# A change to a kernel

A Trainium2 kernel in raw Bass. Each change is traced through the code before it is run; then its result is given, and at the end why.

## The inputs

From the reference program:

~~~python
kernel_name = 'mk_gnn_resnorm_d2_gnn_r8_2f79fb'
~~~

The reference program's inputs, by name, type and shape:

~~~text
x: float32 [6250, 96]
src: int32 [106250]
dst: int32 [106250]
edge_attr_96: float32 [106250, 96]
L0_gnn_W_pre: float32 [96, 96]
L0_gnn_b_pre: float32 [96]
L0_gnn_W1: float32 [96, 96]
L0_gnn_b1: float32 [96]
L0_gnn_W2: float32 [96, 96]
L0_gnn_b2: float32 [96]
L1_gnn_W_lin: float32 [96, 96]
L1_gnn_b_lin: float32 [96]
L1_gnn_W_root: float32 [96, 96]
L1_gnn_b_root: float32 [96]
~~~

## The kernel

This version passes the check below.

~~~python
from contextlib import ExitStack
import concourse.bass as bass
from concourse import mybir
F32 = mybir.dt.float32
I32 = mybir.dt.int32
ALU = mybir.AluOpType
ACT = mybir.ActivationFunctionType
AX = mybir.AxisListType
P = 128
N_NODES, D = 6250, 96
N_EDGES = 106250
EPS = 1e-5
ROWS = 128
UT = 5
GU = 3
BODY_TILES = N_EDGES // ROWS
REM = N_EDGES - BODY_TILES * ROWS
UNITS = BODY_TILES // UT
TAILS = [ROWS] * (BODY_TILES - UNITS * UT) + [REM]
ALL_UNITS = UNITS + 1
COLS = BODY_TILES + 1
GROUPS = UNITS // GU + 1
GT = GU * UT
LAST_COL = (GROUPS - 1) * GT
WIN = 128
WINDOWS = -(-N_NODES // WIN)
GS, ES, MS = 8, 4, 6
EARLY = 6
EARLY_TILES = EARLY * UT
CT = 4
CN = CT * P
NT = -(-N_NODES // P)
NP = NT * P
CHUNKS = -(-NT // CT)
REST = N_NODES - (NT - 1) * P
BATCHES = -(-EARLY_TILES // CT)
XT_AT = (0, 1, 4, 8, CHUNKS)
SLACK = 700
PHASES = (10, 8)
LATER = 2
assert REM > 0 and NT == (CHUNKS - 1) * CT + 1 and UT * D <= 512 and EARLY <= GS
def needed(c):
    edges = -(-N_EDGES * CN * (c + 1) // N_NODES) + SLACK
    return min(-(-edges // (ROWS * GT)), GROUPS)
def group_of(u):
    return min(u // GU, GROUPS - 1)
def first_unit(g):
    return g * GU
def last_unit(g):
    return UNITS if g == GROUPS - 1 else g * GU + GU - 1
def sizes(u):
    return [ROWS] * UT if u < UNITS else TAILS
def schedule(phases):
    after = [[] for _ in range(ALL_UNITS)]
    rest = []
    added = [min(last_unit(g) + LATER, ALL_UNITS) for g in range(GROUPS)]
    for g in range(GROUPS):
        if added[g] < ALL_UNITS:
            after[added[g]].append(("add", g))
        else:
            rest.append(("add", g))
    for c in range(CHUNKS):
        start = added[needed(c) - 1]
        for p in range(phases):
            if start + p < ALL_UNITS and needed(c) < GROUPS - 1:
                after[start + p].append((p, c))
            elif c < CHUNKS - 2:
                rest.append((p, c))
    ends = [("add", GROUPS - 2)] * (("add", GROUPS - 2) in rest)
    ends += [x for x in rest if x[0] != "add"]
    head = ends + [(p, CHUNKS - 2) for p in range(0)]
    two = []
    for p in range(phases):
        two.append((p, CHUNKS - 2))
    one = [(p, CHUNKS - 1) for p in range(phases)]
    last = [("add", GROUPS - 1)] if ("add", GROUPS - 1) in rest else []
    body = two[:2] + last
    for p in range(phases):
        body += two[p + 2:p + 3] + one[p:p + 1]
    return after, head + body
def build(nc, x, xT_in, src, dst, first, edge, edge_tail, W_pre, b_pre, W1, b1, W2, b2,
          WlinT, b_lin, WrootT, b_root, out):
    with ExitStack() as ctx:
        def sb(name, shape, dt=F32):
            return ctx.enter_context(nc.sbuf_tensor(name, shape, dt))
        def sem(name):
            return ctx.enter_context(nc.semaphore(name))
        def sems(name):
            return [sem(name + "_r0"), sem(name + "_r1")]
        table = [nc.dram_tensor("table_h", (NP, D), F32).ap(),
                 nc.dram_tensor("table_t", (NP, D), F32).ap()]
        xT = sb("xT", [D + 1, NP])
        sumT = sb("sumT", [D + 1, NP + WIN])
        x2 = sb("x2", [P, NT, D])
        root = sb("root", [P, NT, D])
        dinv = sb("dinv", [P, NT])
        srcs = sb("srcs", [P, COLS], I32)
        dsts = sb("dsts", [P, COLS], I32)
        base = sb("base", [P, GROUPS], I32)
        rel = sb("rel", [P, COLS])
        taken = sb("taken", [P, GROUPS])
        ident = sb("ident", [P, P])
        iota = sb("iota", [P, WIN])
        win_start = sb("win_start", [P, WINDOWS])
        w_pre = sb("w_pre", [D + 1, D])
        w1 = sb("w1", [D, D])
        b1c = sb("b1c", [D, 1])
        w2 = sb("w2", [D + 1, D])
        w_lin = sb("w_lin", [D + 1, D])
        w_root = sb("w_root", [D + 1, D])
        gath = sb("gath", [P, GS * UT, D])
        edg = sb("edg", [P, ES, UT, D])
        msg = sb("msg", [P, MS, UT, D + 1])
        onehot = sb("onehot", [P, MS, UT, WIN])
        colsT = sb("colsT", [D + 1, 2, CN])
        xc = sb("xc", [P, 2, CT, D])
        y1 = sb("y1", [D + 1, 2, CN])
        y2 = sb("y2", [P, 2, CT, D])
        z = sb("z", [P, 2, CT, D])
        x2c = sb("x2c", [P, 2, CT, D])
        x2T = sb("x2T", [D + 1, 2, CN])
        ship = sb("ship", [P, 2, CT, D])
        bns = sb("bns", [P, 2, CT, 6])
        mean = sb("mean", [P, 2, CT])
        gap = sb("gap", [P, 2, CT])
        gap_sq = sb("gap_sq", [P, 2, CT])
        spread = sb("spread", [P, 2, 2, CT])
        inv = sb("inv", [P, 2, 2, CT])
        slot_idx = sb("slot_idx", [P, UT], I32)
        dst_f = sb("dst_f", [P, UT])
        extent = sb("extent", [P, 6])
        worst = sb("worst", [1, 1])
        flag = sb("flag", [1, 1], I32)
        def bank(name, shape):
            return ctx.enter_context(nc.psum_tensor(name, shape, F32))
        segs = bank("segs", [P, 2, 512])
        bank_a, bank_b, bank_c = (bank(f"bank_{q}", [P, 512]) for q in "abc")
        bank_d = bank("bank_d", [P, 512])
        edg_ps = bank("edg_ps", [P, 2, 512])
        seg = segs[:, :, 0:WIN]
        area_a = (bank_a, segs[:, 0, WIN:2 * WIN])
        area_b = (bank_b, segs[:, 1, WIN:WIN + P])
        area_c = (bank_c, bank_d[:, 0:P])
        iota_ps = bank_d[:, 512 - WIN:512]
        s_pad = sem("s_pad")
        s_ones = sem("s_ones")
        s_init = sem("s_init")
        s_identz = sem("s_identz")
        s_const = sem("s_const")
        s_zero = sem("s_zero")
        s_xT = [sem(f"s_xT{q}") for q in range(4)]
        s_wpre = sem("s_wpre")
        s_src_early = sem("s_src_early")
        s_src = sem("s_src")
        s_dst = sem("s_dst")
        s_w = sem("s_w")
        s_rel = sem("s_rel")
        s_ext = sem("s_ext")
        s_extT = sem("s_extT")
        s_flag = sem("s_flag")
        s_hmm = sem("s_hmm")
        s_h = sem("s_h")
        s_tab = sems("s_tab")
        s_xrows = [sem(f"s_xrows{b}") for b in range(BATCHES)]
        s_xrows_turned = sem("s_xrows_turned")
        s_xrows_kept = sem("s_xrows_kept")
        s_gath = [[sem(f"s_gath{r}_{s}") for s in range(GS)] for r in range(2)]
        s_edge = [sem(f"s_edge{s}") for s in range(ES)]
        s_edge_ps = sem("s_edge_ps")
        s_msg = sem("s_msg")
        s_oh = sems("s_oh")
        s_seg = sems("s_seg")
        s_add = sems("s_add")
        s_cleared = sems("s_cleared")
        s_go = sem("s_go")
        s_lidx = sems("s_lidx")
        s_lgath = sems("s_lgath")
        s_ledge = sem("s_ledge")
        s_lmsg = sem("s_lmsg")
        s_ldst = sems("s_ldst")
        s_lrel = sems("s_lrel")
        s_loh = sems("s_loh")
        s_lseg = sems("s_lseg")
        s_ladd = sems("s_ladd")
        s_xc = [sem(f"s_xc{s}") for s in range(2)]
        s_x1 = sem("s_x1")
        s_y1mm = sem("s_y1mm")
        s_x1n = sem("s_x1n")
        s_y1 = sem("s_y1")
        s_y2mm = sem("s_y2mm")
        s_y2 = sem("s_y2")
        s_zx = sem("s_zx")
        s_z = sem("s_z")
        s_x2 = sem("s_x2")
        s_x2t = sem("s_x2t")
        s_x2T = sem("s_x2T")
        s_tmm = sem("s_tmm")
        s_rmm = sem("s_rmm")
        s_root = sem("s_root")
        s_t = sem("s_t")
        s_agg = sem("s_agg")
        s_aggn = sem("s_aggn")
        s_f1 = sem("s_f1")
        s_f2 = sem("s_f2")
        s_f3 = sem("s_f3")
        s_y = sem("s_y")
        s_out = [sem(f"s_out{s}") for s in range(2)]
        s_stat = sems("s_stat")
        s_mean = sems("s_mean")
        s_var = sems("s_var")
        s_sqrt = sems("s_sqrt")
        s_inv = sems("s_inv")
        s_shipped = [sem(f"s_shipped{s}") for s in range(2)]
        plans = [schedule(n) for n in PHASES]
        def go_round(r, unit, add, step):
            after, rest = plans[r]
            def follow(items):
                for what, i in items:
                    if what == "add":
                        add(i)
                    else:
                        step(what, i, i, i % 2, 1 if i == CHUNKS - 1 else CT)
            for u in range(ALL_UNITS):
                unit(u)
                follow(after[u])
            follow(rest)
        def again(r, step):
            for c in range(CHUNKS):
                n = CHUNKS + c
                for p in range(PHASES[r]):
                    step(p, n, c, n % 2, 1 if c == CHUNKS - 1 else CT)
        def nodes_of(c, tiles=CT):
            return slice(c * CN, c * CN + tiles * P)
        def tiles_of(c, tiles=CT):
            return slice(c * CT, c * CT + tiles)
        def flat(a):
            return a.rearrange("p t d -> p (t d)")
        def rows_of(tab, c, tiles):
            return tab[c * CN:c * CN + tiles * P, :].rearrange("(t p) d -> p t d", p=P)
        def by_tile(bank, tiles, d=D):
            return bank[:, 0:tiles * d].rearrange("p (t d) -> p t d", d=d)
        def per_node(v, tiles):
            return v.unsqueeze(2).to_broadcast([P, tiles, D])
        def gathers_before(r, u):
            from_unit = EARLY if r == 0 else 0
            return sum(16 * len(sizes(v)) for v in range(from_unit, u + 1) if v % GS == u % GS)
        def edges_landed(u):
            return sum(16 * (1 if v < UNITS else len(TAILS)) for v in range(u + 1) if v % ES == u % ES)
        def batch(b):
            return range(b * CT, min((b + 1) * CT, EARLY_TILES))
        def slot_tiles(u):
            s = u % GS
            return slice(s * UT, s * UT + len(sizes(u)))
        def left_flag(eng):
            eng.wait_ge(s_flag, 1)
            reg = eng.alloc_register("left_flag")
            eng.reg_load(reg, flag[0:1, 0:1])
            return reg
        block = ctx.enter_context(nc.Block())
        @block.sync
        def _(sp):
            sp.dma_start(w_pre[0:D, :], W_pre).then_inc(s_wpre, 16)
            for q in range(4):
                cols = slice(XT_AT[q] * CN, min(XT_AT[q + 1] * CN, N_NODES))
                sp.dma_start(xT[0:D, cols], xT_in[:, cols]).then_inc(s_xT[q], 16)
            sp.wait_ge(s_pad, 1)
            sp.dma_start(dsts[0:ROWS, 0:COLS - 1], dst[0]).then_inc(s_dst, 16)
            sp.dma_start(base[:], first.partition_broadcast(P)).then_inc(s_dst, 16)
            sp.dma_start(dsts[0:REM, COLS - 1:COLS], dst[1]).then_inc(s_dst, 16)
            sp.dma_start(srcs[0:ROWS, EARLY_TILES:COLS - 1], src[0][:, EARLY_TILES:]).then_inc(s_src, 16)
            sp.dma_start(srcs[0:REM, COLS - 1:COLS], src[1]).then_inc(s_src, 16)
            def store_h(c, tiles):
                sp.wait_ge(s_h, c + 1)
                sp.dma_start(rows_of(table[0], c, tiles), root[:, tiles_of(c, tiles), :]
                             ).then_inc(s_tab[0], 16)
            def load_edges(u):
                s = u % ES
                if u < UNITS:
                    sp.dma_start(edg[0:ROWS, s].rearrange("p j d -> p (j d)"),
                                 edge[u * ROWS:(u + 1) * ROWS, :]).then_inc(s_edge[s], 16)
                else:
                    for j, k in enumerate(TAILS):
                        sp.dma_start(edg[0:k, s, j, :], edge_tail[j * ROWS:j * ROWS + k, :]
                                     ).then_inc(s_edge[s], 16)
            for c in range(CHUNKS):
                store_h(c, CT if c < CHUNKS - 1 else 1)
            for u in range(ES):
                load_edges(u)
            for dst_tile, src_ap in ((w1[:], W1), (b1c[:], b1),
                                     (w2[0:D, :], W2), (w2[D:D + 1, :], b2),
                                     (w_lin[0:D, :], WlinT), (w_lin[D:D + 1, :], b_lin),
                                     (w_root[0:D, :], WrootT), (w_root[D:D + 1, :], b_root)):
                sp.dma_start(dst_tile, src_ap).then_inc(s_w, 16)
            def unit_0(u):
                if u + ES < ALL_UNITS:
                    sp.wait_ge(s_edge_ps, u + 1)
                    load_edges(u + ES)
            def step_0(p, n, c, s, tiles):
                if p == 0:
                    if n >= 2:
                        sp.wait_ge(s_zx, n - 1)
                    if tiles == CT:
                        sp.dma_start(xc[:, s], rows_of(x, c, CT)).then_inc(s_xc[s], 16)
                    else:
                        sp.dma_start(xc[0:REST, s, 0, :], x[N_NODES - REST:N_NODES, :]
                                     ).then_inc(s_xc[s], 16)
                if p == 9:
                    sp.wait_ge(s_t, n + 1)
                    sp.dma_start(rows_of(table[1], c, tiles), ship[:, s, 0:tiles, :]
                                 ).then_inc(s_shipped[s], 16)
            def step_1(p, n, c, s, tiles):
                if p == 7:
                    sp.wait_ge(s_y, n + 1)
                    if tiles == CT:
                        sp.dma_start(rows_of(out, c, CT), ship[:, s]).then_inc(s_out[s], 16)
                    else:
                        sp.dma_start(out[N_NODES - REST:N_NODES, :], ship[0:REST, s, 0, :]
                                     ).then_inc(s_out[s], 16)
            def nothing(i):
                pass
            flag_reg = left_flag(sp)
            go_round(0, unit_0, nothing, step_0)
            go_round(1, nothing, nothing, step_1)
            with sp.If_ne(flag_reg, 0):
                with sp.Fori(0, UNITS) as g:
                    sp.wait_ge(s_lmsg, g + 1)
                    sp.dma_start(edg[0:ROWS, 0].rearrange("p j d -> p (j d)"),
                                 edge[bass.ds(g * ROWS, ROWS), :]).then_inc(s_ledge, 16)
                sp.wait_ge(s_lmsg, UNITS + 1)
                for j, k in enumerate(TAILS):
                    sp.dma_start(edg[0:k, 0, j, :], edge_tail[j * ROWS:j * ROWS + k, :]
                                 ).then_inc(s_ledge, 16)
                again(0, step_0)
                again(1, step_1)
                for s in range(2):
                    sp.wait_ge(s_out[s], 16 * CHUNKS)
            sp.wait_ge(s_out[0], 16 * (CHUNKS // 2 + 1))
            sp.wait_ge(s_out[1], 16 * (CHUNKS // 2))
        @block.gpsimd
        def _(pool):
            pool.iota(iota[:], [[1, WIN]], base=0, channel_multiplier=0,
                      allow_small_or_imprecise_dtypes=True)
            pool.memset(ident[:], 0.0).then_inc(s_identz, 1)
            pool.wait_ge(s_identz, 1)
            pool.affine_select(out=ident[:], in_=ident[:], compare_op=ALU.not_equal, fill=1.0, base=0,
                               pattern=[[-1, P]], channel_multiplier=1).then_inc(s_const, 1)
            pool.wait_ge(s_src_early, 16)
            for t in range(EARLY_TILES):
                pool.indirect_dma_start(
                    gath[0:ROWS, t, :], None, x,
                    bass.IndirectOffsetOnAxis(ap=srcs[0:ROWS, t:t + 1], axis=0)
                ).then_inc(s_xrows[t // CT], 16)
            pool.iota(win_start[:], [[WIN, WINDOWS]], base=0, channel_multiplier=0,
                      allow_small_or_imprecise_dtypes=True).then_inc(s_const, 1)
            pool.wait_ge(s_src, 16 * 2)
            pool.wait_ge(s_tab[0], 16 * CHUNKS)
            def gather(r, u):
                if r == 0:
                    if u >= GS:
                        pool.wait_ge(s_msg, u - GS + 1)
                elif u >= GS:
                    pool.wait_ge(s_seg[1], group_of(u - GS) + 1)
                for j, k in enumerate(sizes(u)):
                    t = u * UT + j
                    pool.indirect_dma_start(
                        gath[0:k, u % GS * UT + j, :], None, table[r],
                        bass.IndirectOffsetOnAxis(ap=srcs[0:k, t:t + 1], axis=0)
                    ).then_inc(s_gath[r][u % GS], 16)
            for u in range(EARLY, ALL_UNITS):
                gather(0, u)
            pool.wait_ge(s_msg, ALL_UNITS)
            for s in range(2):
                pool.wait_ge(s_shipped[s], 16 * len(range(s, CHUNKS, 2)))
            for u in range(ALL_UNITS):
                gather(1, u)
            flag_reg = left_flag(pool)
            with pool.If_ne(flag_reg, 0):
                for r in range(2):
                    if r == 1:
                        for s in range(2):
                            pool.wait_ge(s_shipped[s], 16 * CHUNKS)
                    with pool.Fori(0, UNITS) as g:
                        pool.wait_ge(s_lidx[r], g + 1)
                        pool.sem_inc(s_go, 1)
                        for j in range(UT):
                            pool.indirect_dma_start(
                                gath[0:ROWS, j, :], None, table[r],
                                bass.IndirectOffsetOnAxis(ap=slot_idx[0:ROWS, j:j + 1], axis=0)
                            ).then_inc(s_lgath[r], 16)
                    pool.wait_ge(s_lidx[r], UNITS + 1)
                    for j, k in enumerate(TAILS):
                        pool.indirect_dma_start(
                            gath[0:k, j, :], None, table[r],
                            bass.IndirectOffsetOnAxis(ap=slot_idx[0:k, j:j + 1], axis=0)
                        ).then_inc(s_lgath[r], 16)
        @block.scalar
        def _(act):
            act.dma_start(srcs[0:ROWS, 0:EARLY_TILES], src[0][:, 0:EARLY_TILES]).then_inc(s_src_early, 16)
            act.dma_start(w_pre[D:D + 1, :], b_pre).then_inc(s_wpre, 16)
            for c in range(CHUNKS):
                tiles = CT if c < CHUNKS - 1 else 1
                act.wait_ge(s_hmm, c + 1)
                act.activation(flat(root[:, tiles_of(c, tiles), :]), (bank_b, bank_c)[c % 2][:, 0:tiles * D],
                               ACT.Gelu).then_inc(s_h, 1)
            act.wait_ge(s_init, 1)
            for b in range(BATCHES + 1):
                if b < BATCHES:
                    act.wait_ge(s_xrows_turned, b + 1)
                    cols = slice(0, len(batch(b)) * P)
                    act.copy(x2T[0:D, b % 2, cols], bank_a[0:D, cols]).then_inc(s_xrows_kept, 1)
                if b > 0:
                    c = CHUNKS + b - 1
                    act.wait_ge(s_hmm, c + 1)
                    tiles = batch(b - 1)
                    act.activation(flat(gath[:, tiles.start:tiles.stop, :]),
                                   (bank_b, bank_c)[c % 2][:, 0:len(tiles) * D], ACT.Gelu
                                   ).then_inc(s_h, 1)
            def unit_0(u):
                s = u % ES
                act.wait_ge(s_edge[s], edges_landed(u))
                if u >= 2:
                    act.wait_ge(s_msg, u - 1)
                if u < UNITS:
                    act.copy(edg_ps[0:ROWS, u % 2, 0:UT * D], edg[0:ROWS, s].rearrange("p j d -> p (j d)")
                             ).then_inc(s_edge_ps, 1)
                else:
                    for j, k in enumerate(TAILS):
                        last = act.copy(edg_ps[0:k, u % 2, j * D:(j + 1) * D], edg[0:k, s, j, :])
                    last.then_inc(s_edge_ps, 1)
            def step_0(p, n, c, s, tiles):
                if p == 2:
                    act.wait_ge(s_y1mm, n + 1)
                    act.activation(y1[0:D, s, 0:tiles * P], area_a[tiles == 1][0:D, 0:tiles * P], ACT.Gelu,
                                   bias=b1c[:, 0:1]).then_inc(s_y1, 1)
                if p == 4:
                    act.wait_ge(s_y2mm, n + 1)
                    act.activation(flat(y2[:, s, 0:tiles]), area_b[tiles == 1][:, 0:tiles * D], ACT.Gelu
                                   ).then_inc(s_y2, 1)
                    act.wait_ge(s_var[0], n + 1)
                    act.activation(spread[:, s, :, 0:tiles], spread[:, s, :, 0:tiles], ACT.Sqrt
                                   ).then_inc(s_sqrt[0], 1)
                if p == 7:
                    act.wait_ge(s_x2t, n + 1)
                    act.copy(x2T[0:D, s, 0:tiles * P], area_a[tiles == 1][0:D, 0:tiles * P]).then_inc(s_x2T, 1)
                if p == 9:
                    act.copy(flat(x2[:, tiles_of(c, tiles), :]), flat(x2c[:, s, 0:tiles]))
                    act.wait_ge(s_rmm, n + 1)
                    act.copy(flat(root[:, tiles_of(c, tiles), :]), area_c[tiles == 1][:, 0:tiles * D]
                             ).then_inc(s_root, 1)
            def step_1(p, n, c, s, tiles):
                if p == 4:
                    act.wait_ge(s_var[1], n + 1)
                    act.activation(spread[:, s, 0, 0:tiles], spread[:, s, 0, 0:tiles], ACT.Sqrt
                                   ).then_inc(s_sqrt[1], 1)
            def nothing(i):
                pass
            flag_reg = left_flag(act)
            act.wait_ge(s_w, 8 * 16)
            act.wait_ge(s_tab[0], 16 * CHUNKS)
            go_round(0, unit_0, nothing, step_0)
            go_round(1, nothing, nothing, step_1)
            with act.If_ne(flag_reg, 0):
                for r in range(2):
                    with act.Fori(0, UNITS) as g:
                        act.wait_ge(s_ladd[r], g * WINDOWS + 1)
                        act.copy(slot_idx[0:ROWS, :], srcs[0:ROWS, bass.ds(g * UT, UT)]
                                 ).then_inc(s_lidx[r], 1)
                    act.wait_ge(s_ladd[r], UNITS * WINDOWS + 1)
                    act.copy(slot_idx[0:ROWS, 0:len(TAILS)], srcs[0:ROWS, UNITS * UT:COLS]
                             ).then_inc(s_lidx[r], 1)
                    again(r, (step_0, step_1)[r])
        def general_dve(dve, r, rows):
            dve.memset(sumT[:], 0.0).then_inc(s_cleared[r], 1)
            dve.wait_ge(s_cleared[r], 1)
            if r == 0:
                dve.wait_ge(s_const, 2)
                dve.sem_inc(s_lmsg, 1)
            dve.sem_inc(s_ladd[r], 1)
            def general_unit(g, ks):
                k, tiles = ROWS, len(ks)
                dve.wait_ge(s_ladd[r], g * WINDOWS + 1)
                dve.tensor_copy(dst_f[0:k, 0:tiles], dsts[0:k, bass.ds(g * UT, tiles)]).then_inc(s_ldst[r], 1)
                if r == 0:
                    dve.wait_ge(s_lgath[0], g * (16 * UT) + 16 * tiles)
                    dve.wait_ge(s_ledge, g * 16 + 16 * (tiles if ks is TAILS else 1))
                    if ks is TAILS:
                        for j, rows_j in enumerate(ks):
                            last = dve.tensor_tensor(msg[0:rows_j, 0, j, 0:D], gath[0:rows_j, j, :],
                                                     edg[0:rows_j, 0, j, :], ALU.mult)
                        last.then_inc(s_lmsg, 1)
                    else:
                        dve.tensor_tensor(msg[0:k, 0, 0:tiles, 0:D], gath[0:k, 0:tiles],
                                          edg[0:k, 0, 0:tiles], ALU.mult).then_inc(s_lmsg, 1)
                with dve.Fori(0, WINDOWS) as w:
                    dve.wait_ge(s_ldst[r], g + 1)
                    dve.wait_ge(s_ladd[r], g * WINDOWS + w + 1)
                    dve.tensor_scalar(rel[0:k, 0:tiles], dst_f[0:k, 0:tiles],
                                      win_start[0:k, bass.ds(w, 1)], None, ALU.subtract
                                      ).then_inc(s_lrel[r], 1)
                    dve.wait_ge(s_lrel[r], g * WINDOWS + w + 1)
                    dve.tensor_tensor(
                        onehot[0:k, 0, 0:tiles],
                        iota_ps[0:k].unsqueeze(1).to_broadcast([k, tiles, WIN]),
                        rel[0:k, 0:tiles].unsqueeze(2).to_broadcast([k, tiles, WIN]),
                        ALU.is_equal).then_inc(s_loh[r], 1)
                    dve.wait_ge(s_lseg[r], g * WINDOWS + w + 1)
                    dve.tensor_tensor(sumT[0:rows, bass.ds(w * WIN, WIN)],
                                      sumT[0:rows, bass.ds(w * WIN, WIN)],
                                      seg[0:rows, 0, :], ALU.add).then_inc(s_ladd[r], 1)
            with dve.Fori(0, UNITS) as g:
                general_unit(g, sizes(0))
            general_unit(UNITS, TAILS)
            dve.wait_ge(s_ladd[r], ALL_UNITS * WINDOWS + 1)
        def mean_and_var(dve, r, n, s, tiles, ready):
            dve.wait_ge(ready, n + 1)
            for t in range(tiles):
                last = dve.bn_stats(bns[:, s, t, :], z[:, s, t, :])
            last.then_inc(s_stat[r], 1)
            dve.wait_ge(s_stat[r], n + 1)
            even, dev_even, odd, dev_odd = (bns[:, s, 0:tiles, q] for q in (1, 2, 4, 5))
            m, g, q, v = mean[:, s, 0:tiles], gap[:, s, 0:tiles], gap_sq[:, s, 0:tiles], \
                spread[:, s, 0, 0:tiles]
            dve.tensor_tensor(m, even, odd, ALU.add)
            dve.tensor_tensor(g, even, odd, ALU.subtract)
            dve.tensor_tensor(v, dev_even, dev_odd, ALU.add).then_inc(s_mean[r], 1)
            dve.wait_ge(s_mean[r], n * 2 + 1)
            dve.tensor_scalar(m, m, 0.5, None, ALU.mult)
            dve.scalar_tensor_tensor(out=q, in0=g, scalar=0.25, in1=g, op0=ALU.mult, op1=ALU.mult)
            dve.tensor_scalar(v, v, 1.0 / D, EPS, ALU.mult, ALU.add).then_inc(s_mean[r], 1)
            dve.wait_ge(s_mean[r], n * 2 + 2)
            dve.tensor_tensor(v, v, q, ALU.add).then_inc(s_var[r], 1)
        def normalise(dve, s, tiles, to):
            for t in range(tiles):
                last = dve.tensor_scalar(to[:, s, t, :], z[:, s, t, :], mean[:, s, t:t + 1],
                                         inv[:, s, 0, t:t + 1], ALU.subtract, ALU.mult)
            return last
        def node_stage_0(dve, p, n, c, s, tiles):
            if p == 0:
                if n < CHUNKS:
                    dve.wait_ge(s_add[0], needed(c))
                if n >= 2:
                    dve.wait_ge(s_x1n, n - 1)
                dve.tensor_tensor(colsT[:, s, 0:tiles * P], sumT[:, nodes_of(c, tiles)],
                                  xT[:, nodes_of(c, tiles)], ALU.add).then_inc(s_x1, 1)
                dve.wait_ge(s_x1, n + 1)
                dve.memset(sumT[:, nodes_of(c, tiles)], 0.0).then_inc(s_zero, 1)
            if p == 3:
                dve.wait_ge(s_x1n, n + 1)
                dve.wait_ge(s_xc[s], n // 2 * 16 + 16)
                turned = by_tile(area_c[tiles == 1], tiles, D + 1)
                dve.tensor_scalar(spread[:, s, 1, 0:tiles], turned[:, :, D], -1.0, 1.0,
                                  ALU.add, ALU.max)
                dve.tensor_tensor(z[:, s, 0:tiles], xc[:, s, 0:tiles], turned[:, :, 0:D], ALU.add
                                  ).then_inc(s_zx, 1)
            if p == 4:
                dve.wait_ge(s_zx, n + 1)
                dve.wait_ge(s_y2, n + 1)
                dve.tensor_tensor(z[:, s, 0:tiles], z[:, s, 0:tiles], y2[:, s, 0:tiles], ALU.add
                                  ).then_inc(s_z, 1)
                mean_and_var(dve, 0, n, s, tiles, s_z)
            if p == 5:
                dve.wait_ge(s_sqrt[0], n + 1)
                dve.reciprocal(inv[:, s, :, 0:tiles], spread[:, s, :, 0:tiles]).then_inc(s_inv[0], 1)
                dve.wait_ge(s_inv[0], n + 1)
                if n >= 2:
                    dve.wait_ge(s_root, n - 1)
                normalise(dve, s, tiles, x2c).then_inc(s_x2, 1)
                dve.tensor_copy(dinv[:, tiles_of(c, tiles)], inv[:, s, 1, 0:tiles])
            if p == 9:
                dve.wait_ge(s_tmm, n + 1)
                if n >= 2:
                    dve.wait_ge(s_shipped[s], n // 2 * 16)
                dve.tensor_tensor(ship[:, s, 0:tiles], by_tile(area_b[tiles == 1], tiles),
                                  per_node(inv[:, s, 1, 0:tiles], tiles), ALU.mult).then_inc(s_t, 1)
        def node_stage_1(dve, p, n, c, s, tiles):
            if p == 0:
                if n < CHUNKS:
                    dve.wait_ge(s_add[1], needed(c))
                if n >= 2:
                    dve.wait_ge(s_aggn, n - 1)
                dve.tensor_copy(colsT[0:D, s, 0:tiles * P], sumT[0:D, nodes_of(c, tiles)]
                                ).then_inc(s_agg, 1)
            if p == 2:
                dve.wait_ge(s_aggn, n + 1)
                dve.tensor_tensor(z[:, s, 0:tiles], by_tile(area_b[tiles == 1], tiles),
                                  per_node(dinv[:, tiles_of(c, tiles)], tiles), ALU.mult
                                  ).then_inc(s_f1, 1)
                dve.wait_ge(s_f1, n + 1)
                dve.tensor_tensor(z[:, s, 0:tiles], z[:, s, 0:tiles], root[:, tiles_of(c, tiles), :],
                                  ALU.add).then_inc(s_f2, 1)
                dve.wait_ge(s_f2, n + 1)
                dve.scalar_tensor_tensor(out=flat(z[:, s, 0:tiles]), in0=flat(z[:, s, 0:tiles]),
                                         scalar=0.0, in1=flat(x2[:, tiles_of(c, tiles), :]),
                                         op0=ALU.max, op1=ALU.add).then_inc(s_f3, 1)
                mean_and_var(dve, 1, n, s, tiles, s_f3)
            if p == 5:
                dve.wait_ge(s_sqrt[1], n + 1)
                dve.reciprocal(inv[:, s, 0, 0:tiles], spread[:, s, 0, 0:tiles]).then_inc(s_inv[1], 1)
                if n == 0:
                    for q in range(2):
                        dve.wait_ge(s_shipped[q], 16 * len(range(q, CHUNKS, 2)))
                if n >= 2:
                    dve.wait_ge(s_out[s], n // 2 * 16)
                dve.wait_ge(s_inv[1], n + 1)
                normalise(dve, s, tiles, ship).then_inc(s_y, 1)
        @block.vector
        def _(dve):
            dve.memset(srcs[:, COLS - 1:COLS], 0)
            dve.memset(dsts[:, COLS - 1:COLS], N_NODES - 1)
            dve.memset(xT[:, N_NODES:NP], 0.0).then_inc(s_pad, 1)
            dve.wait_ge(s_pad, 1)
            for q in range(4):
                dve.memset(xT[D:D + 1, XT_AT[q] * CN:min(XT_AT[q + 1] * CN, NP)], 1.0).then_inc(s_ones, 1)
            dve.wait_ge(s_const, 1)
            dve.tensor_copy(iota_ps, iota[:])
            dve.memset(msg[:, :, :, D:D + 1], 1.0)
            dve.memset(y1[D:D + 1, :, :], 1.0)
            dve.memset(x2T[D:D + 1, :, :], 1.0).then_inc(s_init, 1)
            taken_at = [0] + [needed(c) for c in range(CHUNKS)]
            for c in range(CHUNKS):
                if taken_at[c + 1] > taken_at[c]:
                    dve.memset(taken[:, taken_at[c]:taken_at[c + 1]], float(CN * c))
            dve.memset(sumT[:], 0.0).then_inc(s_zero, 1)
            dve.wait_ge(s_dst, 3 * 16)
            dve.memset(rel[:], 0.0).then_inc(s_rel, 1)
            dve.wait_ge(s_rel, 1)
            dve.tensor_tensor(
                rel[0:ROWS, 0:LAST_COL].rearrange("p (g j) -> p g j", j=GT),
                dsts[0:ROWS, 0:LAST_COL].rearrange("p (g j) -> p g j", j=GT),
                base[0:ROWS, 0:GROUPS - 1].unsqueeze(2).to_broadcast([ROWS, GROUPS - 1, GT]),
                ALU.subtract)
            dve.tensor_tensor(
                rel[0:ROWS, LAST_COL:COLS - 1], dsts[0:ROWS, LAST_COL:COLS - 1],
                base[0:ROWS, GROUPS - 1:GROUPS].to_broadcast([ROWS, COLS - 1 - LAST_COL]), ALU.subtract)
            dve.tensor_tensor(rel[0:REM, COLS - 1:COLS], dsts[0:REM, COLS - 1:COLS],
                              base[0:REM, GROUPS - 1:GROUPS], ALU.subtract)
            dve.tensor_tensor(taken[:], taken[:], base[:], ALU.subtract).then_inc(s_rel, 1)
            dve.wait_ge(s_rel, 2)
            dve.tensor_reduce(extent[:, 0:1], rel[:], AX.X, ALU.max)
            dve.tensor_reduce(extent[:, 1:2], rel[:], AX.X, ALU.min)
            dve.tensor_reduce(extent[:, 5:6], taken[:], AX.X, ALU.max).then_inc(s_ext, 1)
            dve.wait_ge(s_ext, 1)
            dve.tensor_scalar(extent[:, 3:4], extent[:, 0:1], -float(WIN - 1), None, ALU.add)
            dve.tensor_scalar(extent[:, 4:5], extent[:, 1:2], -1.0, None, ALU.mult).then_inc(s_ext, 1)
            dve.wait_ge(s_extT, 1)
            dve.tensor_reduce(worst[:], bank_a[0:1, 0:3 * P], AX.X, ALU.max).then_inc(s_ext, 1)
            dve.wait_ge(s_ext, 3)
            dve.tensor_scalar(flag[:], worst[:], 0.0, None, ALU.is_gt).then_inc(s_flag, 1)
            flag_reg = left_flag(dve)
            dve.wait_ge(s_zero, 1)
            dve.wait_ge(s_init, 1)
            for r in range(2):
                rows = (D + 1, D)[r]
                def unit(u, r=r):
                    s = u % MS
                    if u >= MS:
                        dve.wait_ge(s_seg[r], group_of(u - MS) + 1)
                    if u < UNITS:
                        dve.tensor_tensor(
                            onehot[0:ROWS, s], iota_ps[0:ROWS].unsqueeze(1).to_broadcast([ROWS, UT, WIN]),
                            rel[0:ROWS, u * UT:(u + 1) * UT].unsqueeze(2).to_broadcast([ROWS, UT, WIN]),
                            ALU.is_equal).then_inc(s_oh[r], 1)
                    else:
                        for j, k in enumerate(TAILS):
                            t = u * UT + j
                            last = dve.tensor_tensor(onehot[0:k, s, j, :], iota_ps[0:k, :],
                                                     rel[0:k, t:t + 1].to_broadcast([k, WIN]), ALU.is_equal)
                        last.then_inc(s_oh[r], 1)
                    if r == 1:
                        return
                    dve.wait_ge(s_edge_ps, u + 1)
                    if u < EARLY:
                        dve.wait_ge(s_h, CHUNKS - (-(u + 1) * UT // CT))
                    else:
                        dve.wait_ge(s_gath[0][u % GS], gathers_before(0, u))
                    if u < UNITS:
                        dve.tensor_tensor(
                            msg[0:ROWS, s, :, 0:D], gath[0:ROWS, slot_tiles(u), :],
                            edg_ps[0:ROWS, u % 2, 0:UT * D].rearrange("p (j d) -> p j d", d=D),
                            ALU.mult).then_inc(s_msg, 1)
                    else:
                        for j, k in enumerate(TAILS):
                            last = dve.tensor_tensor(msg[0:k, s, j, 0:D], gath[0:k, u % GS * UT + j, :],
                                                     edg_ps[0:k, u % 2, j * D:(j + 1) * D], ALU.mult)
                        last.then_inc(s_msg, 1)
                def add(g, r=r, rows=rows):
                    b = dve.value_load(base[0:1, g:g + 1], min_val=0, max_val=N_NODES - 1)
                    dve.wait_ge(s_seg[r], g + 1)
                    if g > 0:
                        dve.wait_ge(s_add[r], g)
                    dve.tensor_tensor(sumT[0:rows, bass.ds(b, WIN)], sumT[0:rows, bass.ds(b, WIN)],
                                      seg[0:rows, g % 2, :], ALU.add).then_inc(s_add[r], 1)
                def step(p, n, c, s, tiles, r=r):
                    (node_stage_0, node_stage_1)[r](dve, p, n, c, s, tiles)
                if r == 1:
                    dve.wait_ge(s_root, CHUNKS)
                    dve.wait_ge(s_zero, CHUNKS + 1)
                go_round(r, unit, add, step)
            with dve.If_ne(flag_reg, 0):
                for r in range(2):
                    def step_again(p, n, c, s, tiles, r=r):
                        (node_stage_0, node_stage_1)[r](dve, p, n, c, s, tiles)
                    general_dve(dve, r, (D + 1, D)[r])
                    again(r, step_again)
                    if r == 0:
                        dve.wait_ge(s_root, 2 * CHUNKS)
                        dve.wait_ge(s_zero, 2 * CHUNKS + 1)
        @block.tensor
        def _(pe):
            pe.wait_ge(s_wpre, 32)
            def product(bank, left_T, w, tiles):
                for t in range(tiles):
                    last = pe.matmul(bank[:, t * D:(t + 1) * D], left_T[:, t * P:(t + 1) * P], w[:],
                                     start=True, stop=True)
                return last
            for c in range(CHUNKS):
                tiles = CT if c < CHUNKS - 1 else 1
                if c in XT_AT:
                    pe.wait_ge(s_xT[XT_AT.index(c)], 16)
                    pe.wait_ge(s_ones, XT_AT.index(c) + 1)
                if c >= 2:
                    pe.wait_ge(s_h, c - 1)
                product((bank_b, bank_c)[c % 2], xT[:, c * CN:c * CN + tiles * P], w_pre, tiles
                        ).then_inc(s_hmm, 1)
            pe.wait_ge(s_const, 1)
            for b in range(BATCHES + 1):
                if b < BATCHES:
                    pe.wait_ge(s_xrows[b], 16 * len(batch(b)))
                    if b > 0:
                        pe.wait_ge(s_xrows_kept, b)
                    for t, tile in enumerate(batch(b)):
                        last = pe.transpose(bank_a[0:D, t * P:t * P + ROWS], gath[0:ROWS, tile, :],
                                            ident[0:ROWS, 0:ROWS])
                    last.then_inc(s_xrows_turned, 1)
                if b > 0:
                    c = CHUNKS + b - 1
                    pe.wait_ge(s_h, c - 1)
                    pe.wait_ge(s_xrows_kept, b)
                    product((bank_b, bank_c)[c % 2], x2T[:, (b - 1) % 2], w_pre, len(batch(b - 1))
                            ).then_inc(s_hmm, 1)
            pe.wait_ge(s_ext, 2)
            for q in range(3):
                last = pe.transpose(bank_a[0:1, q * P:(q + 1) * P], extent[:, 3 + q:4 + q], ident[:])
            last.then_inc(s_extT, 1)
            flag_reg = left_flag(pe)
            pe.wait_ge(s_w, 8 * 16)
            pe.wait_ge(s_init, 1)
            def freed(sem, n, tiles):
                before = n if tiles == CT else n - 1
                if before > 0:
                    pe.wait_ge(sem, before)
            def step_0(p, n, c, s, tiles):
                if p == 1:
                    pe.wait_ge(s_x1, n + 1)
                    freed(s_x2T, n, tiles)
                    pe.matmul(area_a[tiles == 1][0:D, 0:tiles * P], w1[:], colsT[0:D, s, 0:tiles * P],
                              start=True, stop=True).then_inc(s_y1mm, 1)
                    freed(s_root, n, tiles)
                    for t in range(tiles):
                        last = pe.transpose(area_c[tiles == 1][:, t * (D + 1):(t + 1) * (D + 1)],
                                            colsT[:, s, t * P:(t + 1) * P], ident[0:D + 1, 0:D + 1])
                    last.then_inc(s_x1n, 1)
                if p == 3:
                    pe.wait_ge(s_y1, n + 1)
                    freed(s_t, n, tiles)
                    product(area_b[tiles == 1], y1[:, s], w2, tiles).then_inc(s_y2mm, 1)
                if p == 6:
                    pe.wait_ge(s_x2, n + 1)
                    for t in range(tiles):
                        last = pe.transpose(area_a[tiles == 1][0:D, t * P:(t + 1) * P], x2c[:, s, t, :], ident[:])
                    last.then_inc(s_x2t, 1)
                if p == 8:
                    pe.wait_ge(s_x2T, n + 1)
                    product(area_b[tiles == 1], x2T[:, s], w_lin, tiles).then_inc(s_tmm, 1)
                    product(area_c[tiles == 1], x2T[:, s], w_root, tiles).then_inc(s_rmm, 1)
            def step_1(p, n, c, s, tiles):
                if p == 1:
                    pe.wait_ge(s_agg, n + 1)
                    freed(s_f1, n, tiles)
                    for t in range(tiles):
                        last = pe.transpose(area_b[tiles == 1][:, t * D:(t + 1) * D],
                                            colsT[0:D, s, t * P:(t + 1) * P], ident[0:D, 0:D])
                    last.then_inc(s_aggn, 1)
            def nothing(i):
                pass
            for r in range(2):
                rows = (D + 1, D)[r]
                def unit(u, r=r, rows=rows):
                    g = group_of(u)
                    pe.wait_ge(s_oh[r], u + 1)
                    if r == 0:
                        pe.wait_ge(s_msg, u + 1)
                    else:
                        pe.wait_ge(s_gath[1][u % GS], gathers_before(1, u))
                    if u == first_unit(g) and g >= 2:
                        pe.wait_ge(s_add[r], g - 1)
                    n = len(sizes(u))
                    for j, k in enumerate(sizes(u)):
                        values = msg[0:k, u % MS, j, 0:rows] if r == 0 else gath[0:k, u % GS * UT + j, 0:rows]
                        last = pe.matmul(seg[0:rows, g % 2, :], values, onehot[0:k, u % MS, j, :],
                                         start=(u == first_unit(g) and j == 0),
                                         stop=(u == last_unit(g) and j == n - 1))
                    if u == last_unit(g):
                        last.then_inc(s_seg[r], 1)
                go_round(r, unit, nothing, (step_0, step_1)[r])
            with pe.If_ne(flag_reg, 0):
                for r in range(2):
                    rows = (D + 1, D)[r]
                    def general_unit(g, ks, r=r, rows=rows):
                        tiles = len(ks)
                        with pe.Fori(0, WINDOWS) as w:
                            if r == 0:
                                pe.wait_ge(s_lmsg, g + 2)
                            else:
                                pe.wait_ge(s_lgath[1], g * (16 * UT) + 16 * tiles)
                            pe.wait_ge(s_loh[r], g * WINDOWS + w + 1)
                            pe.wait_ge(s_ladd[r], g * WINDOWS + w + 1)
                            for j, k in enumerate(ks):
                                values = msg[0:k, 0, j, 0:rows] if r == 0 else gath[0:k, j, 0:rows]
                                last = pe.matmul(seg[0:rows, 0, :], values, onehot[0:k, 0, j, :],
                                                 start=(j == 0), stop=(j == tiles - 1))
                            last.then_inc(s_lseg[r], 1)
                    with pe.Fori(0, UNITS) as g:
                        general_unit(g, sizes(0))
                    general_unit(UNITS, TAILS)
                    again(r, (step_0, step_1)[r])
def kernel(**inputs):
    import numpy as np
    import concourse.bacc as bacc
    from concourse.bass_utils import run_bass_kernel_spmd
    a = {k: np.asarray(v) for k, v in inputs.items()}
    def edge_columns(e):
        body = e[:BODY_TILES * ROWS].reshape(BODY_TILES, ROWS).T
        return body, e[BODY_TILES * ROWS:].reshape(REM, 1)
    src_body, src_tail = edge_columns(a["src"])
    dst_body, dst_tail = edge_columns(a["dst"])
    edge_body = a["edge_attr_96"][:UNITS * UT * ROWS].reshape(UNITS, UT, ROWS, D).transpose(0, 2, 1, 3)
    arrays = {
        "x": a["x"], "xT": a["x"].T,
        "src_body": src_body, "src_tail": src_tail, "dst_body": dst_body, "dst_tail": dst_tail,
        "first": a["dst"][::GT * ROWS][:GROUPS],
        "edge": edge_body.reshape(UNITS * ROWS, UT * D), "edge_tail": a["edge_attr_96"][UNITS * UT * ROWS:],
        "W_pre": a["L0_gnn_W_pre"], "b_pre": a["L0_gnn_b_pre"].reshape(1, D),
        "W1": a["L0_gnn_W1"], "b1": a["L0_gnn_b1"].reshape(D, 1),
        "W2": a["L0_gnn_W2"], "b2": a["L0_gnn_b2"].reshape(1, D),
        "WlinT": a["L1_gnn_W_lin"].T, "b_lin": a["L1_gnn_b_lin"].reshape(1, D),
        "WrootT": a["L1_gnn_W_root"].T, "b_root": a["L1_gnn_b_root"].reshape(1, D),
    }
    arrays = {k: np.ascontiguousarray(v) for k, v in arrays.items()}
    nc = bacc.Bacc("TRN2", target_bir_lowering=False, num_devices=1)
    d = {k: nc.dram_tensor(f"in_{k}", v.shape, mybir.dt.from_np(v.dtype), kind="ExternalInput").ap()
         for k, v in arrays.items()}
    out = nc.dram_tensor("out_y", (N_NODES, D), F32, kind="ExternalOutput").ap()
    build(nc, d["x"], d["xT"], (d["src_body"], d["src_tail"]), (d["dst_body"], d["dst_tail"]),
          d["first"], d["edge"], d["edge_tail"], d["W_pre"], d["b_pre"], d["W1"], d["b1"], d["W2"], d["b2"],
          d["WlinT"], d["b_lin"], d["WrootT"], d["b_root"], out)
    r = run_bass_kernel_spmd(nc, [{f"in_{k}": v for k, v in arrays.items()}], core_ids=[0])
    return r.results[0]["out_y"]
~~~

## The check

Each version is built for the chip and then run in the instruction-level simulator with its race detector on. The run must end, and the outputs must be finite and agree with the reference within bounds. A version can fail by a data race, a semaphore race, a deadlock, NaN or inf, wrong values, a read of memory that it has not written, or a refusal by the build. The simulator fills memory that was never written with NaN and refuses most reads of bytes that still belong to an earlier tile.

## Change 1, to the kernel above

~~~diff
--- before.py
+++ after.py
@@ -10,7 +10,7 @@
 N_NODES, D = 6250, 96
 N_EDGES = 106250
 EPS = 1e-5
-ROWS = 128
+ROWS = 127
 UT = 5
 GU = 3
 BODY_TILES = N_EDGES // ROWS
@@ -66,18 +66,14 @@
                 after[start + p].append((p, c))
             elif c < CHUNKS - 2:
                 rest.append((p, c))
-    ends = [("add", GROUPS - 2)] * (("add", GROUPS - 2) in rest)
-    ends += [x for x in rest if x[0] != "add"]
-    head = ends + [(p, CHUNKS - 2) for p in range(0)]
-    two = []
+    tail = [("add", GROUPS - 2)] * (("add", GROUPS - 2) in rest) + [x for x in rest if x[0] != "add"]
+    two = [(p, CHUNKS - 2) for p in range(phases)]
+    one = [(p, CHUNKS - 1) for p in range(phases)]
+    last = [("add", GROUPS - 1)]
+    tail += two[:2] + last if needed(CHUNKS - 2) < GROUPS else last + two[:2]
     for p in range(phases):
-        two.append((p, CHUNKS - 2))
-    one = [(p, CHUNKS - 1) for p in range(phases)]
-    last = [("add", GROUPS - 1)] if ("add", GROUPS - 1) in rest else []
-    body = two[:2] + last
-    for p in range(phases):
-        body += two[p + 2:p + 3] + one[p:p + 1]
-    return after, head + body
+        tail += two[p + 2:p + 3] + one[p:p + 1]
+    return after, tail
 def build(nc, x, xT_in, src, dst, first, edge, edge_tail, W_pre, b_pre, W1, b1, W2, b2,
           WlinT, b_lin, WrootT, b_root, out):
     with ExitStack() as ctx:
@@ -407,7 +403,9 @@
                 if b < BATCHES:
                     act.wait_ge(s_xrows_turned, b + 1)
                     cols = slice(0, len(batch(b)) * P)
-                    act.copy(x2T[0:D, b % 2, cols], bank_a[0:D, cols]).then_inc(s_xrows_kept, 1)
+                    act.copy(x2T[0:D, b % 2, cols].rearrange("d (t p) -> d t p", p=P)[:, :, 0:ROWS],
+                             bank_a[0:D, cols].rearrange("d (t p) -> d t p", p=P)[:, :, 0:ROWS]
+                             ).then_inc(s_xrows_kept, 1)
                 if b > 0:
                     c = CHUNKS + b - 1
                     act.wait_ge(s_hmm, c + 1)
@@ -615,7 +613,7 @@
             dve.tensor_copy(iota_ps, iota[:])
             dve.memset(msg[:, :, :, D:D + 1], 1.0)
             dve.memset(y1[D:D + 1, :, :], 1.0)
-            dve.memset(x2T[D:D + 1, :, :], 1.0).then_inc(s_init, 1)
+            dve.memset(x2T[:], 1.0).then_inc(s_init, 1)
             taken_at = [0] + [needed(c) for c in range(CHUNKS)]
             for c in range(CHUNKS):
                 if taken_at[c + 1] > taken_at[c]:
~~~

### Trace

1. The diff in order.
   - Hunk 1 sets `ROWS = 127`. It alters the derived tile and unit counts, the edge and index slices, the host layouts, and the partition extents of `srcs`, `dsts`, `rel`, `gath`, `edg`, `msg` and `onehot`.
   - Hunk 2 rewrites the end of `schedule`, where `last` can now precede `two[:2]`. It touches `s_add`, `s_seg` and `sumT` order.
   - Hunk 3 narrows the early ScalarE copy from `bank_a` to `x2T` to 127 columns per tile.
   - Hunk 4 widens the `x2T` memset from row 96 to all 97 rows.

2. Counts. 106250 // 127 = 836 and 836·127 = 106172, so REM = 78. UNITS = 167 (835 tiles), so TAILS = [127, 78]. ALL_UNITS = 168, COLS = 837, GROUPS = 56, GT = 15, LAST_COL = 825. Group 55 holds units 165, 166 and 167. `rel[0:ROWS, 0:LAST_COL]` splits as 55·15, and the rest is 11 columns plus column 836. `first` steps by 1905 and gives ceil(106250/1905) = 56 entries, matching `base`. On the host, 835·127 = 106045 rows reshape to (167, 5, 127, 96), and 205 = 127 + 78 rows remain for `edge_tail`. All shapes agree.

3. `needed(c)` = ceil((8704(c+1)+700)/1905): c=0 gives 5, c=10 gives 51, and c=11 gives 105148/1905 = 55.2, so 56. At 128 rows chunk 11 needed only 55. Does the scheduler still let chunk 11 run before group 55 is added? `added[55]` = min(169, 168) = 168, so that add goes into `rest`, while `added[54]` = 166 goes into `after[166]`. The test `needed(CHUNKS - 2) < GROUPS` is 56 < 56, which is false, so `tail` begins add 55, (0,11), (1,11). VectorE therefore performs the add before `dve.wait_ge(s_add[0], needed(c))` asks for 56. Had the old order remained, that wait would have preceded its own increment; the conditional closes it. Round 1 takes the same branch.

4. Are other chunks misplaced? Chunk 10 starts at `added[50]` = 154 and its ten phases end at unit 163, below 168. Starts are 12 or 15 units apart, since 8704/1905 is 4.57 groups, so ten phases do not overlap the next chunk. Chunks 11 and 12 start at 168 and go to neither `after` nor the first `rest`. They come once each from `two` and `one`, whose relative order is the old one on all engines.

5. Does add 55 wait for ever? It needs `s_seg` = 56, which PE raises at unit 167. PE starts group 55 after `s_add` ≥ 54, supplied by add 53 at `after[163]`. VectorE unit 167 needs `s_seg` ≥ `group_of(161)`+1 = 54, ready when PE finishes unit 161. Add 54 after unit 166 needs PE only through unit 164. No cycle.

6. PSUM sharing with the moved add: `area_b[1]` lies in segs bank 1, and group 55 also uses `g % 2` = 1. Chunk 12's first PE write waits for `s_x1` ≥ 13 (round 1: `s_agg` ≥ 13), raised by VectorE after add 55. The add's read is complete before that increment, so no bank conflict arises.

7. `taken`: `taken_at` runs 0, 5, ..., 51, 56, 56. Chunk 12's range is empty and skipped, yet columns 0..55 are all set. Group 51 begins at edge 97155, about node 5715, above 5632. Group 5 begins near node 560, above 512. A group spans about 112 nodes, inside 128. With these margins the flag is expected to stay clear.

8. The tail now has two tiles. Gathers: slot 7 in round 0 takes units 7, 15, ..., 167, giving 20·80 + 32, exactly what `gathers_before` sums. Edges: `load_edges(167)` issues two DMAs of 16, and `edges_landed` adds 32. Both waits ask for the full total. ScalarE's two `edg_ps` copies and VectorE's two multiplies put the increment on the last one; the Trainium skill's PSUM page states strict FIFO queues for these engines and completion-attached updates. The PE pair uses k = 127 and 78 with start only on j == 0 of unit 165 and stop on the last. In the general path `s_ledge` and `s_lgath` also count two tiles.

9. Partition 127 is never loaded. Is it read? `rel` is fully zeroed before the reductions, so that row contributes 0. `base` and `taken` are full width. `dsts` and `srcs` are read at `0:ROWS`, and column 836 is memset for rows 78 to 126. `onehot`, `msg` and `edg_ps` are read at `0:k`. The extent transposes use wholly written columns.

10. The early path is where row 127 could leak. The transpose writes `bank_a[0:D, t*P:t*P + 127]`, leaving column 127 of each tile unwritten. The narrowed copy reads `[:, :, 0:ROWS]`, shape (96, 4, 127), or (96, 2, 127) for batch 7, with identical shapes on both sides. It is an fp32 PSUM read into SBUF, legal for ScalarE. `product` then reads all 128 columns of `x2T`. Who wrote column 127? The widened memset puts 1.0 there, before any ScalarE copy by `act.wait_ge(s_init, 1)`, and before PE through `s_xrows_kept`. Row 127 of the product is thus finite; GELU writes it to `gath[127]`, which no reader takes.

11. Does slot reuse disturb this? ScalarE's copy b into `x2T[.., b%2]` waits `s_xrows_turned` ≥ b+1. PE issues those transposes after the product of batch b−2; the Trainium skill says matmuls complete in program order. Column 127 stays 1.0 until stage 7, which overwrites whole tiles.

12. Memory and DMA limits: three tensors grow by six 4-byte columns, 72 bytes in all, on a sum near 180 KB, well under 208 KiB. The Trainium skill's DMA page gives 127 partitions k = 1 on HWDGE, which is slow; yet an edge load is 127 runs of 1920 bytes, far below 65,535 descriptors, and the increment is still 16.

13. Weighing: no fault remains. The riskiest new access is PE's read of `x2T` column 127, closed by `dve.memset(x2T[:], 1.0).then_inc(s_init, 1)`. The second is chunk 11 needing group 55, closed by `last + two[:2]`. The forecast is a pass, with residual doubt over the two-tile tail.

Verdict before the run: it passes the check (chance of passing: 88 in 100).

### Result

The version passed the check. It also gave the right result on a Trainium2 chip.

## Why change 1 passed

A near version deadlocked:

~~~text
DeadlockException: Deadlock detected!
simulate(): machine quiescent with 17 timeline(s) still parked — deadlock:
  core 0 I-13682: parked on SemWait { wait: SyncWait { sync_type: semaphore, id: 182, ant_name: Some("s_x1"), wait_mode: sem_ge_imm, wait_value: Some(12), wait_reg: None }, receive_overhead_ns: 12 }
  core 0 I-3299: parked on SemWait { wait: SyncWait { sync_type: semaphore, id: 215, ant_name: Some("s_shipped0"), wait_mode: sem_ge_imm, wait_value: Some(112), wait_reg: None }, receive_overhead_ns: 8 }
[cut]
~~~

From that version to this one:

~~~diff
--- before.py
+++ after.py
@@ -67,16 +67,12 @@
             elif c < CHUNKS - 2:
                 rest.append((p, c))
-    ends = [("add", GROUPS - 2)] * (("add", GROUPS - 2) in rest)
-    ends += [x for x in rest if x[0] != "add"]
-    head = ends + [(p, CHUNKS - 2) for p in range(0)]
-    two = []
+    tail = [("add", GROUPS - 2)] * (("add", GROUPS - 2) in rest) + [x for x in rest if x[0] != "add"]
+    two = [(p, CHUNKS - 2) for p in range(phases)]
+    one = [(p, CHUNKS - 1) for p in range(phases)]
+    last = [("add", GROUPS - 1)]
+    tail += two[:2] + last if needed(CHUNKS - 2) < GROUPS else last + two[:2]
     for p in range(phases):
-        two.append((p, CHUNKS - 2))
-    one = [(p, CHUNKS - 1) for p in range(phases)]
-    last = [("add", GROUPS - 1)] if ("add", GROUPS - 1) in rest else []
-    body = two[:2] + last
-    for p in range(phases):
-        body += two[p + 2:p + 3] + one[p:p + 1]
-    return after, head + body
+        tail += two[p + 2:p + 3] + one[p:p + 1]
+    return after, tail
 def build(nc, x, xT_in, src, dst, first, edge, edge_tail, W_pre, b_pre, W1, b1, W2, b2,
           WlinT, b_lin, WrootT, b_root, out):
~~~

The easiest break is the order of the last add against chunk 11. With `ROWS = 127` a group holds 15·127 = 1905 edges, so `needed(11)` = ceil(105148/1905) = 56, all `GROUPS`; at 128 it is ceil(105148/1920) = 55. `node_stage_0` at p 0 executes `dve.wait_ge(s_add[0], needed(c))`, and only the add of group 55 brings that semaphore to 56. Both run in program order on VectorE.

The near version kept `body = two[:2] + last`, which puts (0, 11) before that add, so VectorE waits for an increment queued behind its own wait. The message shows the consequences: a wait for `s_x1` at 12, which matches PE's `pe.wait_ge(s_x1, n + 1)` for n = 11, and one for `s_shipped0` at 112 = 16·7, gpsimd's wait for the even chunks. VectorE's own wait is not in the printed part of the message; it is likely `s_add` at 56.

Here `last + two[:2]` is taken because 56 < 56 is false. The original kernel was safe under the old order because it needed only 55. The rule comes from the code: an engine must issue an increment before its own wait that needs it.

The unloaded row 127 is kept finite by `dve.memset(x2T[:], 1.0).then_inc(s_init, 1)`.

The trace in hindsight. The forecast was right. Step 3 decided it: it computed 56 against 55, found the branch `last + two[:2]`, and said that the old order would have put the wait before its own increment, which is the near version's deadlock. The recounts agree: chunk 10 ends at unit 163, add 54 follows unit 166, slot 7 gathers 20·80 + 32, and the three tensors grow by 72 bytes. The run settles the doubt left over the two-tile tail on the main path, with `TAILS` = [127, 78]. The general path, entered only if the flag is set, is not shown to have run.

To carry over. When a tile size changes in a kernel with a hand-built schedule, recompute each wait count at the ends, and check that an engine's own increment comes before its wait wherever the count now reaches the last group.
